# A change to a kernel

A Trainium2 kernel in Tile. Each change is traced through the code before it is run; then its result is given, and at the end why.

## The inputs

The reference program's inputs, by name, type and shape:

~~~text
L0_attn_x: float32 [16, 256, 128]
L0_attn_W_in: float32 [128, 256]
L0_attn_conv_x_w: float32 [4, 1, 128]
L0_attn_conv_x_b: float32 [128]
L0_attn_conv_z_w: float32 [4, 1, 128]
L0_attn_conv_z_b: float32 [128]
L0_attn_W_xdbl: float32 [128, 96]
L0_attn_W_dt: float32 [64, 128]
L0_attn_inv_dt: float32 [128]
L0_attn_D: float32 [128]
L0_attn_W_out: float32 [256, 128]
L0_attn_b_out: float32 [128]
L0_ffn_Wqkv: float32 [6, 128, 3072]
L0_ffn_q_scale: float32 [6, 64]
L0_ffn_k_scale: float32 [6, 64]
L0_ffn_Wo: float32 [6, 1024, 128]
L0_ffn_ln_g: float32 [6, 128]
L0_ffn_ln_b: float32 [6, 128]
L0_ffn_W1: float32 [6, 128, 682]
L0_ffn_b1: float32 [6, 682]
L0_ffn_W2: float32 [6, 341, 128]
L0_ffn_b2: float32 [6, 128]
~~~

## The kernel

This version passes the check below.

~~~python
from contextlib import ExitStack
import concourse.bass as bass
import concourse.tile as tile
from concourse import mybir
from concourse._compat import with_exitstack
from concourse.masks import make_identity
FP = mybir.dt.float32
BF = mybir.dt.bfloat16
AF = mybir.ActivationFunctionType
ALU = mybir.AluOpType
AX = mybir.AxisListType
B, L, DM = 16, 256, 128
NT = B * L
DEPTH = 6
H, DH, W = 16, 64, 32
NP = H // 2
DI = 341
CH = [(0, 128), (128, 128), (256, DI - 256)]
NS, DTR = 16, 64
G = 512
NG = NT // G
NB = L // 128
VW = DH + 1
@with_exitstack
def tile_kernel(ctx: ExitStack, tc: tile.TileContext, a, out):
    nc = tc.nc
    PSUM = bass.MemoryType.PSUM
    const = ctx.enter_context(tc.tile_pool(name="const", bufs=1))
    wts = ctx.enter_context(tc.tile_pool(name="wts", bufs=1))
    p = ctx.enter_context(tc.tile_pool(name="at", bufs=1))
    ff = ctx.enter_context(tc.tile_pool(name="ff", bufs=1))
    mb = ctx.enter_context(tc.tile_pool(name="mb", bufs=1))
    ps = ctx.enter_context(tc.tile_pool(name="ps", bufs=3, space=PSUM))
    ps1 = ctx.enter_context(tc.tile_pool(name="ps1", bufs=2, space=PSUM))
    def psum(name):
        return ps.tile([128, 1024], FP, name=name, tag="ps")
    def bank(name):
        return ps1.tile([128, G], FP, name=name, tag="ps1")
    xT = const.tile([128, B, L + 1], FP, name="xT")
    nc.gpsimd.memset(xT[64:128, :, 0:1], 0.0)
    halves = ((slice(0, 64), 0), (slice(64, 128), 1))
    sT = const.tile([128, NT], FP, name="sT")
    x_rows = a["x"].rearrange("(n p) d -> p n d", p=128)
    out_rows = out.rearrange("(n p) d -> p n d", p=128)
    ident = const.tile([128, 128], FP, name="ident")
    make_identity(nc, ident)
    mhalf = const.tile([128, 2 * H], FP, name="mhalf")
    nc.gpsimd.memset(mhalf, -0.5)
    mask_f = p.tile([128, 2, 64], FP, name="mask_f")
    nc.gpsimd.dma_start(out=mask_f, in_=a["mask"])
    mask = const.tile([128, 2, 64], BF, name="mask")
    nc.vector.tensor_copy(mask, mask_f)
    ident_h = const.tile([128, 128], BF, name="ident_h")
    nc.vector.tensor_copy(ident_h, ident)
    rot = const.tile([128, NB, 4, DH], FP, name="rot")
    nc.gpsimd.dma_start(out=rot, in_=a["rot"])
    lnp = const.tile([128, 2, DEPTH], FP, name="lnp")
    nc.gpsimd.dma_start(out=lnp, in_=a["ln"])
    b1 = const.tile([128, DEPTH, 6], FP, name="b1")
    nc.gpsimd.dma_start(out=b1, in_=a["b1"])
    b2 = const.tile([128, DEPTH], FP, name="b2")
    nc.gpsimd.dma_start(out=b2, in_=a["b2"])
    w_in = const.tile([128, 2 * DM], FP, name="w_in")
    nc.gpsimd.dma_start(out=w_in, in_=a["W_in"])
    w_xd = const.tile([128, DTR + 2 * NS], FP, name="w_xd")
    nc.gpsimd.dma_start(out=w_xd, in_=a["W_xdbl"])
    w_dt = const.tile([DTR, DM], FP, name="w_dt")
    nc.gpsimd.dma_start(out=w_dt, in_=a["W_dt"])
    w_out = const.tile([128, 2, DM], FP, name="w_out")
    nc.gpsimd.dma_start(out=w_out, in_=a["W_out"].rearrange("(c p) m -> p c m", p=128))
    mp = const.tile([128, 13], FP, name="mp")
    nc.gpsimd.dma_start(out=mp, in_=a["mp"])
    wqkv_of, wo_of, ffw_of, tab_of = {}, {}, {}, {}
    def load_wqkv(layer, i):
        w = wts.tile([128, H * DH], FP, name=f"wqkv{i}")
        nc.sync.dma_start(out=w, in_=a["Wqkv"][layer, :, i * 1024 : (i + 1) * 1024])
        wqkv_of[layer, i] = w
    def load_wo(layer):
        wo = wts.tile([128, NP, DM], FP, name="wo")
        nc.sync.dma_start(out=wo, in_=a["Wo"][layer].rearrange("(c p) m -> p c m", p=128))
        wo_of[layer] = wo
    def load_ffn_weights(layer):
        w1 = wts.tile([128, 2 * DI], FP, name="w1")
        nc.sync.dma_start(out=w1, in_=a["W1"][layer])
        w2 = wts.tile([128, 3, DM], FP, name="w2")
        for c, (c0, n) in enumerate(CH):
            nc.sync.dma_start(out=w2[0:n, c, :], in_=a["W2"][layer, c0 : c0 + n, :])
        ffw_of[layer] = w1, w2
    def load_tab(layer):
        qks = wts.tile([128, 4 * DH], FP, name="qks", bufs=2)
        nc.gpsimd.dma_start(out=qks, in_=a["qks"][layer].partition_broadcast(128))
        tab = wts.tile([128, NB, 4 * DH], FP, name="tab", bufs=2)
        nc.vector.tensor_tensor(
            tab,
            rot.rearrange("p n f d -> p n (f d)"),
            qks.unsqueeze(1).to_broadcast([128, NB, 4 * DH]),
            ALU.mult,
        )
        tab_of[layer] = tab
    def row_stats(pool, xt):
        mv = pool.tile([128, 4, 2], FP, name="mv", bufs=2)
        for i in range(4):
            st = pool.tile([128, 6], FP, name="st", bufs=2)
            nc.vector.bn_stats(st, xt[:, i, :])
            nc.vector.bn_aggr(mv[:, i, :], st)
        rstd = pool.tile([128, 4], FP, name="rstd", bufs=2)
        nc.vector.tensor_scalar_add(rstd, mv[:, :, 1], 1e-5)
        nc.gpsimd.tensor_tensor(rstd, rstd, mhalf[:, 0:4], ALU.pow)
        return mv, rstd
    def row_norm(xt, mv, rstd, name):
        pt = bank(name)
        for i in range(4):
            nc.vector.tensor_scalar(
                xt[:, i, :], xt[:, i, :], mv[:, i, 0:1], rstd[:, i : i + 1],
                ALU.subtract, ALU.mult,
            )
            nc.tensor.transpose(pt[:, i * 128 : (i + 1) * 128], xt[:, i, :], ident)
        return pt
    def load_rows(pool, g, name):
        xt = pool.tile([128, 4, DM], FP, name=name)
        nc.sync.dma_start(out=xt, in_=x_rows[:, 4 * g : 4 * g + 4, :])
        return xt
    def first_norm(g):
        xt = load_rows(ff, g, "xt")
        pt = row_norm(xt, *row_stats(ff, xt), "pt1")
        for hh, o in halves:
            nc.scalar.copy(
                xT[hh, 2 * g : 2 * g + 2, o : o + L], pt[hh].rearrange("p (s t) -> p s t", s=2)
            )
    def scan_branch():
        for g in range(NG):
            xt = load_rows(mb, g, "xt_")
            yield
            stats = row_stats(mb, xt)
            yield
            pt = row_norm(xt, *stats, "pt1")
            xg = mb.tile([128, G], FP, name="xg")
            nc.scalar.copy(xg, pt)
            yield
            cvs = []
            for half in range(2):
                pz = bank("pz")
                nc.tensor.matmul(
                    pz, w_in[:, half * 128 : (half + 1) * 128], xg, start=True, stop=True
                )
                pad = mb.tile([128, 2, L + 3], FP, name="pad")
                nc.gpsimd.memset(pad[:, :, 0:1], 0.0)
                nc.gpsimd.memset(pad[:, :, L + 1 : L + 3], 0.0)
                nc.scalar.copy(pad[:, :, 1 : L + 1], pz.rearrange("p (s t) -> p s t", s=2))
                cv = mb.tile([128, 2, L], FP, name=f"cv{half}")
                k0 = 5 * half
                nc.vector.tensor_scalar(
                    cv, pad[:, :, 0:L], mp[:, k0 : k0 + 1], mp[:, k0 + 4 : k0 + 5],
                    ALU.mult, ALU.add,
                )
                for k in range(1, 4):
                    nc.vector.scalar_tensor_tensor(
                        cv, pad[:, :, k : k + L], mp[:, k0 + k : k0 + k + 1], cv,
                        ALU.mult, ALU.add,
                    )
                cvs.append(cv.rearrange("p s t -> p (s t)"))
                yield
            for cv in cvs:
                nc.scalar.activation(cv, cv, AF.Silu)
            u, z = cvs
            yield
            pl = bank("pl")
            nc.tensor.matmul(pl[0:DTR], w_xd[:, 0:DTR], u, start=True, stop=True)
            low = mb.tile([DTR, G], FP, name="w")
            nc.scalar.copy(low, pl[0:DTR])
            yield
            pd = bank("pd")
            nc.tensor.matmul(pd, w_dt, low, start=True, stop=True)
            delta = v = mb.tile([128, G], FP, name="v")
            nc.vector.tensor_scalar(v, pd, mp[:, 10:11], mp[:, 10:11], ALU.add, ALU.add)
            e = mb.tile([128, G], FP, name="e")
            nc.scalar.activation(e, v, AF.Abs)
            nc.scalar.activation(e, e, AF.Exp, scale=-1.0)
            yield
            w = mb.tile([128, G], FP, name="w")
            nc.vector.tensor_scalar_add(w, e, 2.0)
            nc.vector.reciprocal(w, w)
            yield
            nc.gpsimd.tensor_tensor(w, w, e, ALU.mult)
            w2_ = e
            nc.gpsimd.tensor_tensor(w2_, w, w, ALU.mult)
            yield
            q = mb.tile([128, G], FP, name="q")
            nc.vector.tensor_scalar_mul(q, w2_, 1.0 / 17.0)
            for k in range(7, 0, -1):
                nc.vector.scalar_tensor_tensor(
                    q, q, 1.0 / (2 * k + 1), w2_, ALU.add, ALU.mult
                )
                if k == 4:
                    yield
            yield
            nc.vector.scalar_tensor_tensor(q, q, 1.0, w, ALU.add, ALU.mult)
            nc.vector.tensor_scalar_max(v, v, 0.0)
            nc.vector.scalar_tensor_tensor(delta, q, 2.0, v, ALU.mult, ALU.add)
            du = mb.tile([128, G], FP, name="du")
            nc.vector.tensor_tensor(du, delta, u, ALU.mult)
            nc.gpsimd.memset(delta[:, L : L + 1], 1e30)
            y = mb.tile([128, G], FP, name="xg")
            nc.vector.tensor_scalar_mul(y, u, mp[:, 11:12])
            yield
            for n in range(NS):
                pb, pc = bank("pb"), bank("pc")
                for to, col in ((pb, DTR + n), (pc, DTR + NS + n)):
                    nc.tensor.matmul(
                        to, w_xd[:, col : col + 1].to_broadcast([128, 128]), u,
                        start=True, stop=True,
                    )
                dA = mb.tile([128, G], FP, name="dA", bufs=2)
                nc.scalar.activation(dA, delta, AF.Exp, scale=-float(n + 1))
                dBu = mb.tile([128, G], FP, name="dBu")
                nc.vector.tensor_tensor(dBu, pb, du, ALU.mult)
                hs = mb.tile([128, G], FP, name="hs", bufs=2)
                nc.vector.tensor_tensor_scan(hs, dA, dBu, 0.0, ALU.mult, ALU.add)
                nc.vector.tensor_tensor(hs, pc, hs, ALU.mult)
                nc.gpsimd.tensor_tensor(y, y, hs, ALU.add)
                yield
            po = bank("po")
            nc.tensor.matmul(po, w_out[:, 0, :], y, start=True, stop=False)
            nc.tensor.matmul(po, w_out[:, 1, :], z, start=False, stop=True)
            nc.scalar.activation(
                sT[:, g * G : (g + 1) * G], po, AF.Identity, bias=mp[:, 12:13]
            )
            yield
    def feed_forward(layer, g):
        if g == 0:
            load_ffn_weights(layer)
        w1, w2 = ffw_of[layer]
        pt = bank("pt1")
        for i in range(4):
            c0 = (i % NB) * 128
            nc.tensor.transpose(
                pt[:, i * 128 : (i + 1) * 128], xT[:, 2 * g + i // NB, c0 : c0 + 128], ident
            )
        xt = ff.tile([128, 4, DM], FP, name="xt")
        nc.scalar.copy(xt, pt.rearrange("p (n d) -> p n d", n=4))
        stats = row_stats(ff, xt)
        yield
        pt = row_norm(xt, *stats, "pt1")
        xn = ff.tile([128, G], FP, name="xn")
        nc.scalar.activation(
            xn, pt, AF.Identity,
            bias=lnp[:, 1, layer : layer + 1], scale=lnp[:, 0, layer : layer + 1],
        )
        yield
        u = ff.tile([128, 3, G], FP, name="u")
        for c, (c0, n) in enumerate(CH):
            ph = psum("ph")
            for i in range(2):
                nc.tensor.matmul(
                    ph[0:n, i * G : (i + 1) * G],
                    w1[:, i * DI + c0 : i * DI + c0 + n],
                    xn,
                    start=True,
                    stop=True,
                )
            gl = ff.tile([128, G], FP, name="gl", bufs=2)
            nc.scalar.activation(
                gl[0:n], ph[0:n, G : 2 * G], AF.Gelu, bias=b1[0:n, layer, 3 + c : 4 + c]
            )
            nc.vector.scalar_tensor_tensor(
                u[0:n, c, :],
                ph[0:n, 0:G],
                b1[0:n, layer, c : c + 1],
                gl[0:n],
                ALU.add,
                ALU.mult,
            )
        yield
        po = bank("po")
        for c, (c0, n) in enumerate(CH):
            nc.tensor.matmul(po, w2[0:n, c, :], u[0:n, c, :], start=(c == 0), stop=(c == 2))
        for hh, o in halves:
            res = xT[hh, 2 * g : 2 * g + 2, o : o + L]
            nc.vector.scalar_tensor_tensor(
                res,
                po[hh].rearrange("p (s t) -> p s t", s=2),
                b2[hh, layer : layer + 1],
                res,
                ALU.add,
                ALU.add,
            )
        if layer == DEPTH - 1:
            ending.append(g)
    def end(g):
        xr = load_rows(ff, g, "xr")
        sg = ff.tile([128, 2, L], FP, name="xn")
        for hh, o in halves:
            nc.scalar.activation(sg[hh], xT[hh, 2 * g : 2 * g + 2, o : o + L], AF.Silu)
        sg = sg.rearrange("p s t -> p (s t)")
        nc.vector.tensor_tensor(sg, sg, sT[:, g * G : (g + 1) * G], ALU.mult)
        pt = bank("pt1")
        for i in range(4):
            cc = slice(i * 128, (i + 1) * 128)
            nc.tensor.transpose(pt[:, cc], sg[:, cc], ident)
        nc.vector.tensor_tensor(xr, pt.rearrange("p (n d) -> p n d", n=4), xr, ALU.add)
        nc.sync.dma_start(out=out_rows[:, 4 * g : 4 * g + 4, :], in_=xr)
    BL = B * NB
    blocks = [dict(layer=n // BL, s=n % BL // NB, blk=n % NB) for n in range(DEPTH * BL)]
    kT_of = {}
    def project(n, i):
        b = blocks[n]
        layer, s, blk = b["layer"], b["s"], b["blk"]
        if n % BL == 0:
            load_wqkv(layer, i)
            if i == 0:
                load_tab(layer)
        wq = wqkv_of[layer, i]
        xb = xT[:, s, blk * 128 : (blk + 1) * 128]
        pq = psum("pq")
        for c in range(2):
            cc = slice(c * 512, (c + 1) * 512)
            nc.tensor.matmul(pq[:, cc], xb, wq[:, cc], start=True, stop=True)
        if i == 2:
            return values(n, pq)
        sq = p.tile([128, 1024], FP, name="sq", bufs=2)
        nc.scalar.activation(sq, pq, AF.Square)
        tab = tab_of[layer]
        cos = tab[:, blk, 2 * i * DH : (2 * i + 1) * DH]
        sin = tab[:, blk, (2 * i + 1) * DH : (2 * i + 2) * DH]
        t1 = p.tile([128, 1024], FP, name="t1", bufs=5)
        nc.vector.tensor_tensor(
            t1.rearrange("p (h d) -> p h d", h=H),
            pq.rearrange("p (h d) -> p h d", h=H),
            cos.unsqueeze(1).to_broadcast([128, H, DH]),
            ALU.mult,
        )
        t2 = p.tile([128, 1024], FP, name="t2")
        nc.vector.tensor_tensor(
            t2.rearrange("p (h f d) -> p h f d", h=H, f=2),
            pq.rearrange("p (h f d) -> p h f d", h=H, f=2)[:, :, ::-1, :],
            sin.rearrange("p (f d) -> p f d", f=2)
            .unsqueeze(1)
            .to_broadcast([128, H, 2, DH // 2]),
            ALU.mult,
        )
        nc.gpsimd.tensor_tensor(t1, t1, t2, ALU.add)
        b.setdefault("sq", []).append(sq)
        b.setdefault("qk", []).append(t1)
    def values(n, pq):
        b = blocks[n]
        blk = b["blk"]
        vt = b["vt"] = p.tile([128, 2, NP * VW], FP, name="vt", bufs=2)
        v4 = vt.rearrange("p r (c d) -> p r c d", c=NP)
        nc.gpsimd.memset(v4[:, :, :, DH : DH + 1], 1.0)
        nc.scalar.copy(
            v4[:, :, :, 0:DH].rearrange("p r c d -> p c r d"),
            pq.rearrange("p (c r d) -> p c r d", c=NP, r=2),
        )
        v2 = b["v2"] = p.tile([128, 4, NP * VW], FP, name="v2", bufs=2)
        for r in range(2):
            o = r * 64
            if blk == 0:
                nc.gpsimd.memset(v2[o : o + W, 0, :], 0.0)
            else:
                before = blocks[n - 1]["vt"]
                nc.sync.dma_start(out=v2[o : o + W, 0, :], in_=before[96:128, r, :])
            nc.sync.dma_start(out=v2[o + W : o + 64, 0, :], in_=vt[0:W, r, :])
            for j in range(1, 4):
                nc.sync.dma_start(
                    out=v2[o : o + 64, j, :], in_=vt[W * (j - 1) : W * (j + 1), r, :]
                )
    def scale(n):
        b = blocks[n]
        ss = p.tile([128, 2 * H], FP, name="ss", bufs=2)
        for i in range(2):
            nc.vector.tensor_reduce(
                ss[:, i * H : (i + 1) * H],
                b["sq"][i].rearrange("p (h d) -> p h d", h=H),
                AX.X,
                ALU.add,
            )
        rn = p.tile([128, 2 * H], FP, name="rn", bufs=2)
        nc.vector.tensor_scalar_max(ss, ss, 1e-24)
        nc.gpsimd.tensor_tensor(rn, ss, mhalf, ALU.pow)
        for i in range(2):
            t3 = b["qk"][i].rearrange("p (h d) -> p h d", h=H)
            nc.gpsimd.tensor_tensor(
                t3,
                t3,
                rn[:, i * H : (i + 1) * H].unsqueeze(2).to_broadcast([128, H, DH]),
                ALU.mult,
            )
    def transposed(to, of):
        pt = psum("pt")
        for c in range(NP):
            cc = slice(c * 128, (c + 1) * 128)
            nc.tensor.transpose(pt[:, cc], of[:, cc], ident)
        nc.scalar.copy(to, pt.rearrange("p (c t) -> p c t", c=NP))
    def turn(n):
        b = blocks[n]
        s, blk = (b["layer"], b["s"]), b["blk"]
        if blk == 0:
            kT_of[s] = p.tile([128, NP, W + L], FP, name="kT", bufs=2)
            nc.gpsimd.memset(kT_of[s][:, :, 0:W], 0.0)
        b["kT"] = kT_of[s]
        b["qT"] = p.tile([128, NP, 128], FP, name="qT")
        for i in range(2):
            to = b["qT"] if i == 0 else b["kT"][:, :, W + blk * 128 : W + (blk + 1) * 128]
            transposed(to, b["qk"][i])
    def score(n):
        b = blocks[n]
        blk, qT, kT = b["blk"], b["qT"], b["kT"]
        pscore = psum("pscore")
        sc4 = pscore.rearrange("p (r c k) -> p r c k", r=2, c=NP)
        m = mask[:, 0 if blk == 0 else 1, :]
        for r in range(2):
            nc.tensor.matmul(
                sc4[:, r],
                ident_h,
                m.unsqueeze(1).to_broadcast([128, NP, 64]),
                start=True,
                stop=False,
                skip_group_check=True,
            )
        for c in range(NP):
            for j in range(4):
                jj = slice(j * W, (j + 1) * W)
                k0 = blk * 128 + j * W
                for r in range(2):
                    rr = slice(r * 64, (r + 1) * 64)
                    nc.tensor.matmul(
                        sc4[jj, r, c, :],
                        qT[rr, c, jj],
                        kT[rr, c, k0 : k0 + 64],
                        start=False,
                        stop=True,
                        skip_group_check=True,
                    )
        top = p.tile([128, H], FP, name="top", bufs=2)
        nc.vector.tensor_reduce(top, pscore.rearrange("p (h k) -> p h k", h=H), AX.X, ALU.max)
        at = b["at"] = p.tile([128, 1024], FP, name="at")
        nc.vector.tensor_tensor(
            at.rearrange("p (c r k) -> p r c k", c=NP, r=2),
            sc4,
            top.rearrange("p (r c) -> p r c", r=2).unsqueeze(3).to_broadcast([128, 2, NP, 64]),
            ALU.subtract,
        )
        nc.scalar.activation(at, at, AF.Exp, scale=8.0)
    def turn_weights(n):
        b = blocks[n]
        b["aT"] = p.tile([128, NP, 128], FP, name="aT")
        transposed(b["aT"], b["at"])
    def attend(n):
        b = blocks[n]
        aT, v2 = b["aT"], b["v2"]
        b["o"] = p.tile([128, 1024], FP, name="o")
        o5 = b["o"].rearrange("p (b c r d) -> p r b c d", b=2, c=4, r=2)
        den = p.tile([128, 2, 2, 4], FP, name="den", bufs=2)
        for r in range(2):
            rr = slice(r * 64, (r + 1) * 64)
            pav = psum("pav")
            av4 = pav.rearrange("p (b x) -> p b x", b=2)[:, :, 0 : 4 * VW].rearrange(
                "p b (c d) -> p b c d", c=4
            )
            for c in range(NP):
                for j in range(4):
                    jj = slice(j * W, (j + 1) * W)
                    nc.tensor.matmul(
                        av4[jj, c // 4, c % 4, :],
                        aT[rr, c, jj],
                        v2[rr, j, c * VW : (c + 1) * VW],
                        start=True,
                        stop=True,
                    )
            nc.vector.reciprocal(den[:, r].unsqueeze(3), av4[:, :, :, DH : DH + 1])
            nc.vector.tensor_tensor(
                o5[:, r],
                av4[:, :, :, 0:DH],
                den[:, r].unsqueeze(3).to_broadcast([128, 2, 4, DH]),
                ALU.mult,
            )
    def turn_out(n):
        b = blocks[n]
        b["oT"] = p.tile([128, NP, 128], FP, name="oT")
        transposed(b["oT"], b["o"])
    def close(n):
        b = blocks[n]
        if n % BL == 0:
            load_wo(b["layer"])
        wo = wo_of[b["layer"]]
        pw = bank("pw")
        for c in range(NP):
            nc.tensor.matmul(
                pw[:, 0:128],
                wo[:, c, :],
                b["oT"][:, c, :],
                start=(c == 0),
                stop=(c == NP - 1),
            )
        t0 = b["blk"] * 128
        for hh, o in halves:
            res = xT[hh, b["s"], t0 + o : t0 + o + 128]
            nc.vector.tensor_tensor(res, pw[hh, 0:128], res, ALU.add)
    scan, feeds, ending = scan_branch(), [], []
    def feed():
        if feeds:
            try:
                next(feeds[0])
            except StopIteration:
                feeds.pop(0)
    last = DEPTH * BL - 1
    for n in range(-3, last + 1):
        if -3 <= n <= 4:
            first_norm(n + 3)
        def do(step, ahead, *args):
            if 0 <= n + ahead <= last:
                step(n + ahead, *args)
        do(turn_weights, 0)
        do(score, 1)
        do(project, 3, 0)
        do(attend, 0)
        for _ in range(2 if n % 12 == 0 else 1):
            next(scan, None)
        do(project, 3, 1)
        do(turn_out, 0)
        do(project, 1, 2)
        do(turn, 2)
        feed()
        do(close, 0)
        do(scale, 3)
        if n >= 0 and n % 4 == 3:
            feeds.append(feed_forward(blocks[n]["layer"], n % BL // 4))
    for _ in scan:
        pass
    while feeds:
        feed()
    for g in ending:
        end(g)
def _constants():
    import numpy as np
    f = np.float32
    row, key = np.arange(128)[:, None] % W, np.arange(64)[None, :]
    seen = (key >= row) & (key <= row + W)
    first = seen & ((np.arange(128)[:, None] >= W) | (key >= W))
    mask = np.where(np.stack([first, seen], 1), f(0), f(-1e30)).astype(f)
    half = np.arange(0, DH, 2, dtype=f)
    inv_freq = f(1) / f(10000) ** (half / f(DH))
    t = np.arange(L, dtype=f)
    freqs = t[:, None] * inv_freq[None, :]
    freqs = np.concatenate([freqs, freqs], -1)
    base = (half + f(0.4 * DH)) / f(1.4 * DH)
    power = (t - f(L // 2)) / f(W // 2)
    scale = base[None, :] ** power[:, None]
    scale = np.concatenate([scale, scale], -1)
    cos, sin = np.cos(freqs), np.sin(freqs)
    sin = np.concatenate([-sin[:, : DH // 2], sin[:, DH // 2 :]], -1)
    inv = f(1) / scale
    rot = np.stack([cos * scale, sin * scale, cos * inv, sin * inv], 1).astype(f)
    rot = rot.reshape(NB, 128, 4, DH).transpose(1, 0, 2, 3)
    return np.ascontiguousarray(mask), np.ascontiguousarray(rot)
def _laid_out(i):
    import numpy as np
    def n(name):
        return np.asarray(i[name])
    mask, rot = _constants()
    qs, ks = n("L0_ffn_q_scale"), n("L0_ffn_k_scale")
    def halves_swapped(s):
        return np.concatenate([s[:, DH // 2 :], s[:, : DH // 2]], -1)
    b1 = np.zeros((128, DEPTH, 6), np.float32)
    for part in range(2):
        for c, (c0, m) in enumerate(CH):
            at = part * DI + c0
            b1[:m, :, 3 * part + c] = n("L0_ffn_b1")[:, at : at + m].T
    mp = [n("L0_attn_conv_x_w")[:, 0, :].T, n("L0_attn_conv_x_b")[:, None]]
    mp += [n("L0_attn_conv_z_w")[:, 0, :].T, n("L0_attn_conv_z_b")[:, None]]
    mp += [n(f"L0_attn_{k}")[:, None] for k in ("inv_dt", "D", "b_out")]
    arrays = {
        "x": n("L0_attn_x").reshape(NT, DM),
        "W_in": n("L0_attn_W_in"),
        "W_xdbl": n("L0_attn_W_xdbl"),
        "W_dt": n("L0_attn_W_dt"),
        "W_out": n("L0_attn_W_out"),
        "mp": np.concatenate(mp, 1),
        "Wqkv": n("L0_ffn_Wqkv"),
        "Wo": n("L0_ffn_Wo"),
        "W1": n("L0_ffn_W1"),
        "W2": n("L0_ffn_W2"),
        "qks": np.concatenate([qs, halves_swapped(qs), ks, halves_swapped(ks)], 1),
        "ln": np.stack([n("L0_ffn_ln_g").T, n("L0_ffn_ln_b").T], 1),
        "b1": b1,
        "b2": n("L0_ffn_b2").T,
        "mask": mask,
        "rot": rot,
    }
    return {k: np.ascontiguousarray(v) for k, v in arrays.items()}
def kernel(**inputs):
    import concourse.bacc as bacc
    from concourse.bass_utils import run_bass_kernel_spmd as run
    nc = bacc.Bacc("TRN2", target_bir_lowering=False, num_devices=1)
    arrays = _laid_out(inputs)
    aps = {
        k: nc.dram_tensor(f"in_{k}", v.shape, mybir.dt.from_np(v.dtype), kind="ExternalInput").ap()
        for k, v in arrays.items()
    }
    out = nc.dram_tensor("out", (NT, DM), FP, kind="ExternalOutput").ap()
    with tile.TileContext(nc) as tc:
        tile_kernel(tc, aps, out)
    r = run(nc, [{f"in_{k}": v for k, v in arrays.items()}], core_ids=[0])
    return r.results[0]["out"].reshape(B, L, DM)
~~~

## The check

Each version is built for the chip and then run in the instruction-level simulator with its race detector on. The run must end, and the outputs must be finite and agree with the reference within bounds. A version can fail by a data race, a semaphore race, a deadlock, NaN or inf, wrong values, a read of memory that it has not written, or a refusal by the build. The simulator fills memory that was never written with NaN and refuses most reads of bytes that still belong to an earlier tile. Tile gives a tile its slot at its first write; tiles of one tag take their slots in the order in which the code first writes them, while other ready work may be reordered; a deadlock over slots is found when the kernel is built.

## Change 1, to the kernel above

~~~diff
--- before.py
+++ after.py
@@ -30,12 +30,15 @@
     p = ctx.enter_context(tc.tile_pool(name="at", bufs=1))
     ff = ctx.enter_context(tc.tile_pool(name="ff", bufs=1))
     mb = ctx.enter_context(tc.tile_pool(name="mb", bufs=1))
-    ps = ctx.enter_context(tc.tile_pool(name="ps", bufs=3, space=PSUM))
-    ps1 = ctx.enter_context(tc.tile_pool(name="ps1", bufs=2, space=PSUM))
-    def psum(name):
-        return ps.tile([128, 1024], FP, name=name, tag="ps")
+    psx = ctx.enter_context(tc.tile_pool(name="psx", bufs=2, space=PSUM))
+    psy = ctx.enter_context(tc.tile_pool(name="psy", bufs=1, space=PSUM))
+    psz = ctx.enter_context(tc.tile_pool(name="psz", bufs=2, space=PSUM))
+    def two_x(name):
+        return psx.tile([128, 1024], FP, name=name, tag="x")
+    def two_y(name):
+        return psy.tile([128, 1024], FP, name=name, tag="y")
     def bank(name):
-        return ps1.tile([128, G], FP, name=name, tag="ps1")
+        return psz.tile([128, G], FP, name=name, tag="z")
     xT = const.tile([128, B, L + 1], FP, name="xT")
     nc.gpsimd.memset(xT[64:128, :, 0:1], 0.0)
     halves = ((slice(0, 64), 0), (slice(64, 128), 1))
@@ -108,12 +111,17 @@
         nc.gpsimd.tensor_tensor(rstd, rstd, mhalf[:, 0:4], ALU.pow)
         return mv, rstd
     def row_norm(xt, mv, rstd, name):
-        pt = bank(name)
+        normed(xt, mv, rstd)
+        return turned(xt, name)
+    def normed(xt, mv, rstd):
         for i in range(4):
             nc.vector.tensor_scalar(
                 xt[:, i, :], xt[:, i, :], mv[:, i, 0:1], rstd[:, i : i + 1],
                 ALU.subtract, ALU.mult,
             )
+    def turned(xt, name):
+        pt = bank(name)
+        for i in range(4):
             nc.tensor.transpose(pt[:, i * 128 : (i + 1) * 128], xt[:, i, :], ident)
         return pt
     def load_rows(pool, g, name):
@@ -240,16 +248,19 @@
         nc.scalar.copy(xt, pt.rearrange("p (n d) -> p n d", n=4))
         stats = row_stats(ff, xt)
         yield
-        pt = row_norm(xt, *stats, "pt1")
+        normed(xt, *stats)
+        yield
+        pt = turned(xt, "pt1")
         xn = ff.tile([128, G], FP, name="xn")
         nc.scalar.activation(
             xn, pt, AF.Identity,
             bias=lnp[:, 1, layer : layer + 1], scale=lnp[:, 0, layer : layer + 1],
         )
         yield
+        yield
         u = ff.tile([128, 3, G], FP, name="u")
         for c, (c0, n) in enumerate(CH):
-            ph = psum("ph")
+            ph = two_y("ph") if c == 1 else two_x("ph")
             for i in range(2):
                 nc.tensor.matmul(
                     ph[0:n, i * G : (i + 1) * G],
@@ -270,6 +281,7 @@
                 ALU.add,
                 ALU.mult,
             )
+        yield
         yield
         po = bank("po")
         for c, (c0, n) in enumerate(CH):
@@ -286,6 +298,7 @@
             )
         if layer == DEPTH - 1:
             ending.append(g)
+        yield
     def end(g):
         xr = load_rows(ff, g, "xr")
         sg = ff.tile([128, 2, L], FP, name="xn")
@@ -301,8 +314,16 @@
         nc.sync.dma_start(out=out_rows[:, 4 * g : 4 * g + 4, :], in_=xr)
     BL = B * NB
     blocks = [dict(layer=n // BL, s=n % BL // NB, blk=n % NB) for n in range(DEPTH * BL)]
-    kT_of = {}
-    def project(n, i):
+    vts = [const.tile([128, 2, NP, VW], FP, name=f"vt{i}") for i in range(NB)]
+    v2s = [const.tile([128, 4, NP * VW], FP, name=f"v2{i}") for i in range(NB)]
+    kTs = [const.tile([128, NP, W + L], FP, name=f"kT{i}") for i in range(2)]
+    for t in vts:
+        nc.gpsimd.memset(t[:, :, :, DH : DH + 1], 1.0)
+    for o in (0, 64):
+        nc.gpsimd.memset(v2s[0][o : o + W, 0, :], 0.0)
+    for t in kTs:
+        nc.gpsimd.memset(t[:, :, 0:W], 0.0)
+    def product(n, i, pq):
         b = blocks[n]
         layer, s, blk = b["layer"], b["s"], b["blk"]
         if n % BL == 0:
@@ -311,25 +332,29 @@
                 load_tab(layer)
         wq = wqkv_of[layer, i]
         xb = xT[:, s, blk * 128 : (blk + 1) * 128]
-        pq = psum("pq")
         for c in range(2):
             cc = slice(c * 512, (c + 1) * 512)
             nc.tensor.matmul(pq[:, cc], xb, wq[:, cc], start=True, stop=True)
-        if i == 2:
-            return values(n, pq)
+        return pq
+    def project(n, i):
+        pq = blocks[n]["pq"] = product(n, i, two_x("pq"))
         sq = p.tile([128, 1024], FP, name="sq", bufs=2)
         nc.scalar.activation(sq, pq, AF.Square)
-        tab = tab_of[layer]
+        blocks[n].setdefault("sq", []).append(sq)
+    def rotate(n, i):
+        b = blocks[n]
+        blk, pq = b["blk"], b["pq"]
+        tab = tab_of[b["layer"]]
         cos = tab[:, blk, 2 * i * DH : (2 * i + 1) * DH]
         sin = tab[:, blk, (2 * i + 1) * DH : (2 * i + 2) * DH]
-        t1 = p.tile([128, 1024], FP, name="t1", bufs=5)
+        t1 = p.tile([128, 1024], FP, name="t1", bufs=4)
         nc.vector.tensor_tensor(
             t1.rearrange("p (h d) -> p h d", h=H),
             pq.rearrange("p (h d) -> p h d", h=H),
             cos.unsqueeze(1).to_broadcast([128, H, DH]),
             ALU.mult,
         )
-        t2 = p.tile([128, 1024], FP, name="t2")
+        t2 = p.tile([128, 1024], FP, name="t2", bufs=2)
         nc.vector.tensor_tensor(
             t2.rearrange("p (h f d) -> p h f d", h=H, f=2),
             pq.rearrange("p (h f d) -> p h f d", h=H, f=2)[:, :, ::-1, :],
@@ -339,25 +364,22 @@
             ALU.mult,
         )
         nc.gpsimd.tensor_tensor(t1, t1, t2, ALU.add)
-        b.setdefault("sq", []).append(sq)
         b.setdefault("qk", []).append(t1)
-    def values(n, pq):
+    def values(n):
         b = blocks[n]
         blk = b["blk"]
-        vt = b["vt"] = p.tile([128, 2, NP * VW], FP, name="vt", bufs=2)
-        v4 = vt.rearrange("p r (c d) -> p r c d", c=NP)
-        nc.gpsimd.memset(v4[:, :, :, DH : DH + 1], 1.0)
+        pq = product(n, 2, two_x("pq"))
+        vt = vts[blk]
         nc.scalar.copy(
-            v4[:, :, :, 0:DH].rearrange("p r c d -> p c r d"),
+            vt[:, :, :, 0:DH].rearrange("p r c d -> p c r d"),
             pq.rearrange("p (c r d) -> p c r d", c=NP, r=2),
         )
-        v2 = b["v2"] = p.tile([128, 4, NP * VW], FP, name="v2", bufs=2)
+        vt = vt.rearrange("p r c d -> p r (c d)")
+        v2 = v2s[blk]
         for r in range(2):
             o = r * 64
-            if blk == 0:
-                nc.gpsimd.memset(v2[o : o + W, 0, :], 0.0)
-            else:
-                before = blocks[n - 1]["vt"]
+            if blk:
+                before = vts[blk - 1].rearrange("p r c d -> p r (c d)")
                 nc.sync.dma_start(out=v2[o : o + W, 0, :], in_=before[96:128, r, :])
             nc.sync.dma_start(out=v2[o + W : o + 64, 0, :], in_=vt[0:W, r, :])
             for j in range(1, 4):
@@ -374,39 +396,30 @@
                 AX.X,
                 ALU.add,
             )
-        rn = p.tile([128, 2 * H], FP, name="rn", bufs=2)
+        rn = b["rn"] = p.tile([128, 2 * H], FP, name="rn", bufs=3)
         nc.vector.tensor_scalar_max(ss, ss, 1e-24)
         nc.gpsimd.tensor_tensor(rn, ss, mhalf, ALU.pow)
-        for i in range(2):
-            t3 = b["qk"][i].rearrange("p (h d) -> p h d", h=H)
-            nc.gpsimd.tensor_tensor(
-                t3,
-                t3,
-                rn[:, i * H : (i + 1) * H].unsqueeze(2).to_broadcast([128, H, DH]),
-                ALU.mult,
-            )
-    def transposed(to, of):
-        pt = psum("pt")
+        t3 = b["qk"][1].rearrange("p (h d) -> p h d", h=H)
+        nc.gpsimd.tensor_tensor(
+            t3, t3, rn[:, H : 2 * H].unsqueeze(2).to_broadcast([128, H, DH]), ALU.mult
+        )
+    def transposed(to, of, pt):
         for c in range(NP):
             cc = slice(c * 128, (c + 1) * 128)
             nc.tensor.transpose(pt[:, cc], of[:, cc], ident)
         nc.scalar.copy(to, pt.rearrange("p (c t) -> p c t", c=NP))
     def turn(n):
         b = blocks[n]
-        s, blk = (b["layer"], b["s"]), b["blk"]
-        if blk == 0:
-            kT_of[s] = p.tile([128, NP, W + L], FP, name="kT", bufs=2)
-            nc.gpsimd.memset(kT_of[s][:, :, 0:W], 0.0)
-        b["kT"] = kT_of[s]
-        b["qT"] = p.tile([128, NP, 128], FP, name="qT")
-        for i in range(2):
-            to = b["qT"] if i == 0 else b["kT"][:, :, W + blk * 128 : W + (blk + 1) * 128]
-            transposed(to, b["qk"][i])
+        blk = b["blk"]
+        kT = b["kT"] = kTs[b["s"] % 2]
+        qT = b["qT"] = p.tile([128, NP, 128], FP, name="qT")
+        transposed(qT, b["qk"][0], two_y("pt"))
+        transposed(kT[:, :, W + blk * 128 : W + (blk + 1) * 128], b["qk"][1], two_x("pt"))
     def score(n):
         b = blocks[n]
         blk, qT, kT = b["blk"], b["qT"], b["kT"]
-        pscore = psum("pscore")
-        sc4 = pscore.rearrange("p (r c k) -> p r c k", r=2, c=NP)
+        pscore = two_y("pscore")
+        sc4 = b["sc4"] = pscore.rearrange("p (r c k) -> p r c k", r=2, c=NP)
         m = mask[:, 0 if blk == 0 else 1, :]
         for r in range(2):
             nc.tensor.matmul(
@@ -431,53 +444,73 @@
                         stop=True,
                         skip_group_check=True,
                     )
-        top = p.tile([128, H], FP, name="top", bufs=2)
-        nc.vector.tensor_reduce(top, pscore.rearrange("p (h k) -> p h k", h=H), AX.X, ALU.max)
+        top = p.tile([128, 2, NP], FP, name="top", bufs=2)
+        nc.vector.tensor_reduce(
+            top.rearrange("p r c -> p (r c)"),
+            pscore.rearrange("p (h k) -> p h k", h=H),
+            AX.X,
+            ALU.max,
+        )
+        nb = b["nb"] = p.tile([128, 2, NP], FP, name="nb", bufs=2)
+        nc.vector.scalar_tensor_tensor(
+            nb, top, -1.0, b["rn"][:, 0:H].rearrange("p (c r) -> p r c", r=2),
+            ALU.mult, ALU.mult,
+        )
+    def soften(n):
+        b = blocks[n]
         at = b["at"] = p.tile([128, 1024], FP, name="at")
-        nc.vector.tensor_tensor(
-            at.rearrange("p (c r k) -> p r c k", c=NP, r=2),
-            sc4,
-            top.rearrange("p (r c) -> p r c", r=2).unsqueeze(3).to_broadcast([128, 2, NP, 64]),
-            ALU.subtract,
-        )
-        nc.scalar.activation(at, at, AF.Exp, scale=8.0)
+        for h in range(H):
+            c, r = h // 2, h % 2
+            nc.scalar.activation(
+                at[:, h * 64 : (h + 1) * 64], b["sc4"][:, r, c, :], AF.Exp,
+                bias=b["nb"][:, r, c : c + 1], scale=b["rn"][:, h : h + 1],
+            )
     def turn_weights(n):
         b = blocks[n]
         b["aT"] = p.tile([128, NP, 128], FP, name="aT")
-        transposed(b["aT"], b["at"])
+        transposed(b["aT"], b["at"], two_x("pt"))
     def attend(n):
         b = blocks[n]
-        aT, v2 = b["aT"], b["v2"]
-        b["o"] = p.tile([128, 1024], FP, name="o")
-        o5 = b["o"].rearrange("p (b c r d) -> p r b c d", b=2, c=4, r=2)
-        den = p.tile([128, 2, 2, 4], FP, name="den", bufs=2)
-        for r in range(2):
-            rr = slice(r * 64, (r + 1) * 64)
-            pav = psum("pav")
-            av4 = pav.rearrange("p (b x) -> p b x", b=2)[:, :, 0 : 4 * VW].rearrange(
-                "p b (c d) -> p b c d", c=4
-            )
-            for c in range(NP):
-                for j in range(4):
-                    jj = slice(j * W, (j + 1) * W)
+        aT, v2 = b["aT"], v2s[b["blk"]]
+        o = b["o"] = p.tile([128, 1024], FP, name="o")
+        den = p.tile([128, H], FP, name="den", bufs=2)
+        pav, pav2 = two_x("pav"), bank("pav2")
+        av = pav.rearrange("p (b x) -> p b x", b=2)[:, :, 0 : 7 * VW].rearrange(
+            "p b (c d) -> p b c d", c=7
+        )
+        av2 = pav2[:, 0 : 2 * VW].rearrange("p (c d) -> p c d", c=2)
+        for c in (7, 0, 1, 2, 3, 4, 5, 6):
+            for j in range(4):
+                jj = slice(j * W, (j + 1) * W)
+                for r in range(2):
+                    rr = slice(r * 64, (r + 1) * 64)
+                    h = 2 * c + r
                     nc.tensor.matmul(
-                        av4[jj, c // 4, c % 4, :],
+                        av2[jj, h - 14, :] if h >= 14 else av[jj, h // 7, h % 7, :],
                         aT[rr, c, jj],
                         v2[rr, j, c * VW : (c + 1) * VW],
                         start=True,
                         stop=True,
                     )
-            nc.vector.reciprocal(den[:, r].unsqueeze(3), av4[:, :, :, DH : DH + 1])
-            nc.vector.tensor_tensor(
-                o5[:, r],
-                av4[:, :, :, 0:DH],
-                den[:, r].unsqueeze(3).to_broadcast([128, 2, 4, DH]),
-                ALU.mult,
-            )
+        nc.vector.reciprocal(den[:, 14:16].unsqueeze(2), av2[:, :, DH : DH + 1])
+        nc.vector.tensor_tensor(
+            o[:, 896:1024].rearrange("p (c d) -> p c d", c=2),
+            av2[:, :, 0:DH],
+            den[:, 14:16].unsqueeze(2).to_broadcast([128, 2, DH]),
+            ALU.mult,
+        )
+        den4 = den[:, 0:14].rearrange("p (b c) -> p b c", b=2).unsqueeze(3)
+        nc.vector.reciprocal(den4, av[:, :, :, DH : DH + 1])
+        nc.vector.tensor_tensor(
+            o[:, 0:896].rearrange("p (b c d) -> p b c d", b=2, c=7),
+            av[:, :, :, 0:DH],
+            den4.to_broadcast([128, 2, 7, DH]),
+            ALU.mult,
+        )
     def turn_out(n):
         b = blocks[n]
         b["oT"] = p.tile([128, NP, 128], FP, name="oT")
-        transposed(b["oT"], b["o"])
+        transposed(b["oT"], b["o"], two_y("pt"))
     def close(n):
         b = blocks[n]
         if n % BL == 0:
@@ -496,6 +529,7 @@
         for hh, o in halves:
             res = xT[hh, b["s"], t0 + o : t0 + o + 128]
             nc.vector.tensor_tensor(res, pw[hh, 0:128], res, ALU.add)
+        blocks[n] = None
     scan, feeds, ending = scan_branch(), [], []
     def feed():
         if feeds:
@@ -504,33 +538,43 @@
             except StopIteration:
                 feeds.pop(0)
     last = DEPTH * BL - 1
-    for n in range(-3, last + 1):
-        if -3 <= n <= 4:
-            first_norm(n + 3)
-        def do(step, ahead, *args):
-            if 0 <= n + ahead <= last:
-                step(n + ahead, *args)
-        do(turn_weights, 0)
-        do(score, 1)
-        do(project, 3, 0)
-        do(attend, 0)
-        for _ in range(2 if n % 12 == 0 else 1):
+    with tc.manual_schedule():
+        for g in range(2):
+            first_norm(g)
+        for n in range(-3, last + 1):
+            if 0 <= n + 3 <= 5:
+                first_norm(n + 5)
+            def do(step, ahead, *args):
+                if 0 <= n + ahead <= last:
+                    step(n + ahead, *args)
+            do(scale, 2)
+            do(turn_weights, 0)
+            do(score, 1)
+            do(project, 3, 0)
+            do(soften, 1)
+            do(rotate, 3, 0)
+            do(attend, 0)
             next(scan, None)
-        do(project, 3, 1)
-        do(turn_out, 0)
-        do(project, 1, 2)
-        do(turn, 2)
-        feed()
-        do(close, 0)
-        do(scale, 3)
-        if n >= 0 and n % 4 == 3:
-            feeds.append(feed_forward(blocks[n]["layer"], n % BL // 4))
-    for _ in scan:
-        pass
-    while feeds:
-        feed()
-    for g in ending:
-        end(g)
+            feed()
+            do(project, 3, 1)
+            do(rotate, 3, 1)
+            do(turn_out, 0)
+            do(values, 1)
+            do(turn, 2)
+            feed()
+            if n % 4 == 0:
+                next(scan, None)
+            do(close, 0)
+            if ending:
+                end(ending.pop(0))
+            if n >= 0 and n % 4 == 3:
+                feeds.append(feed_forward(n // BL, n % BL // 4))
+        for _ in scan:
+            pass
+        while feeds:
+            feed()
+        for g in ending:
+            end(g)
 def _constants():
     import numpy as np
     f = np.float32
@@ -550,6 +594,7 @@
     cos, sin = np.cos(freqs), np.sin(freqs)
     sin = np.concatenate([-sin[:, : DH // 2], sin[:, DH // 2 :]], -1)
     inv = f(1) / scale
+    inv = f(8) * inv
     rot = np.stack([cos * scale, sin * scale, cos * inv, sin * inv], 1).astype(f)
     rot = rot.reshape(NB, 128, 4, DH).transpose(1, 0, 2, 3)
     return np.ascontiguousarray(mask), np.ascontiguousarray(rot)
~~~

### Trace

1. Hunks in order.
 - Pools become `psx` (2 tiles of two banks), `psy` (1 of two), `psz` (2 of one).
 - `row_norm` splits into `normed` and `turned`. `feed_forward` gains yields and takes `ph` from x, y, x.
 - `vts`, `v2s`, `kTs` become fixed tensors with one-time memsets. `project` splits into `product`, `project`, `rotate`, `values`; `t1` has 4 slots, `t2` has 2.
 - `scale` keeps `rn` (3 slots) and scales only k. `score` makes `nb`; `soften` does 16 exps with pointer bias and scale.
 - `attend` packs 14 heads into `pav` and 2 into `pav2`, with r innermost. `close` clears `blocks[n]`.
 - The main loop moves under `tc.manual_schedule()`, `end` moves into the loop, and the k tables gain a factor 8.

2. PSUM space. 2·2 + 1·2 + 2·1 = 8 banks, exactly the eight present.

3. SBUF space, bytes per partition.
 - const: xT 16448, sT 16384, small tables 6412, vts 8320, v2s 16640, kTs 18432 = 82636.
 - wts: 12288 + 4096 + 2728 + 1536 + 2048 + 4096 = 26792.
 - at: mask_f 512, sq 8192, t1 16384, t2 8192, ss 256, rn 384, five 4096 tiles 20480, top, nb and den 384 = 54784.
 - ff: 144 + 2048·3 + 6144 + 4096 = 16528.
 - mb: 144 + 2048·2 + 2072 + 4096 + 2048·5 + 4096 + 2048 + 4096 = 30888.
 - Total 211628. Rounding to 32 bytes adds about 180, giving 211808 against about 212,800. The passing version is 256 lower, since `rn` and `nb` grow by 128 each, while `t1` loses the 4096 that `t2` gains. It fits by about 1,000.

4. x and y slots in an in-order schedule. Does `pscore` (y, one slot) survive until `soften`? Between `do(score, 1)` and `do(soften, 1)` stands only `project(n+3, 0)`, which takes x. Then `rotate` finishes that `pq` before `attend` takes x. `feed` runs after `rotate(…, 0)` and again after `turn`, with no y tile open. Each `bank` tile is used up inside one step. No slot cycle appears.

5. SBUF slots. `t1`: at n=0, block 2 holds two and block 3 takes two; `turn(2)` reads block 2's before n=1 writes block 4's. Four suffice. `sq`: `scale(2)` opens iteration 0, before `project(3, 0)` writes. `rn`: blocks n+1 and n+2 are live, 2 of 3.

6. First trips. n=-3 projects block 0 after groups 0 and 1 are normed. `scale(0)` comes at n=-2 and `turn(0)` follows. `values(0)` and `score(0)` run at n=-1, `attend(0)` at n=0. `first_norm(n+5)` covers groups 2 to 7 for n=-3..2; block 8 is projected only at n=5. Every read has a writer.

7. Fixed tensors. `values(n+1)` writes `v2s[blk]` of the other parity from `attend(n)`'s read, and `attend(n-1)` is already traced. For blk 1, `vts[0]` comes from the preceding iteration. `v2s[0][o:o+W, 0]` stays zero because blk 0 writes only from `o + W`. `kTs[s % 2]` for s+2 is turned at n=2s+2, after the last score at n=2s. `blocks[n] = None` hits nothing later: feeds use `n // BL`.

8. Feed timing. Calls 1 to 8 fall two per iteration: appended at n=3, the residual is call 7 at n=7, the pop call 8. The next append follows at n=7. For g=7 of a layer the residual lands at relative n=35, while next-layer blocks 28 onward are projected from n=57. Order holds.

9. `end` against `sT`. The scan has 8·30 = 240 steps. By n=167 there were 171+42 = 213 calls, past the 30 needed by group 0. At n=191 it is 195+48 = 243, all done. `end(7)` runs after the loop.

10. Score mathematics. `sc4` is raw q times normalised k times 8, from `inv = f(8) * inv`. Softmax needs rn_q·(s − top); `nb` = −top·rn with `(c r) -> p r c`, which maps head 2c+r properly. Exp writes `at[:, h * 64 …]`, the old (c r k) order. Masked −1e30·rn gives 0. Operands are [128,1] pointers in SBUF and a PSUM read by ScalarE: legal. Values agree.

11. `attend` layout. 7·65 = 455 of 512 columns, so one matmul stays in one bank. Bank 0 holds h 0..6, bank 1 h 7..13, `pav2` 14 and 15. `o[:, 0:896]` in (b c d) is h·64+d, right for `turn_out`. Each group is one matmul with start and stop, so cleared bits hurt no partial sum.

12. Question: may consecutive matmuls in `attend` run at once on one bank? For c=7, j=0 the r=0 trip reads `aT[0:64, …]` and `v2[0:64, …]` and writes `av2[0:32, 0, :]`. The r=1 trip reads partitions 64:128 and writes `av2[0:32, 1, :]`. These are row tiles 0 and 64, the same column tile, the same bank and the same quadrant, 65 fp32 columns each. c=0 repeats it in `pav` bank 0 with h 0 and 1, c=3 in h 6 (bank 0) and 7 (bank 1), which is apart; c=6, h 12 and 13, is again one bank.

13. What orders them? Both are TensorE instructions, and within one tensor queue order alone is given between two of them, with no semaphore; that is expressly insufficient across row tiles. The Trainium skill's tensor engine page says matmuls on different row groups overlap, starting about 4 ns apart. Its PSUM page says two TensorE writes from different row tiles of one tiling mode into one bank × quadrant raise `PSUM_COLLISION` at four or more columns. Ends in program order do not help, since the streams overlap.

14. Compare the removed form: `pav = psum("pav")` sat inside `for r in range(2)`, so each row tile had its own banks. `score` keeps `(r c k)`, with r=0 in one bank and r=1 in the other. Only the new `attend` mixes them. No wait or instruction separates the pair.

15. Others. `end` shares tag `xn` with a feed whose `xn` is finished by call 7. What `manual_schedule` does internally is not printed, so nothing is rested on it.

16. Weighing. Space, slots, data order and arithmetic all close. The unordered row-tile writes into one bank × quadrant in `attend` occur in every block from block 0, on every schedule. The forecast is a PSUM bank conflict; the remaining doubt is whether the check models two TensorE streams against each other.

Verdict before the run: it fails with a data race (chance of passing: 36 in 100).

### Result

The version failed with a data race.

~~~text
PsumBankConflict: PSUM bank conflict (core 0): PE WRITE(pav2_675) and the earlier PE WRITE(pav2_675) both use PSUM bank 7, partitions 0-31, and nothing orders them: the earlier instruction is PE instruction #221 and engine PE is only synchronized with PE instructions through #150. PSUM collision: two Tensor Engine matmuls from different row tiles (stationary operands at SBUF partitions 0 and 64, tiling mode 64x32) write the same PSUM bank quadrant (partitions 0-31 and 0-31) without ordering. The PE array runs different row tiles of one tiling mode concurrently; on trn2 this is NRT error 1004 (PSUM_COLLISION) at 4 or more fp32 columns per matmul and silently wrong sums at 1-2 columns.
Prior Instruction I-676 :  PE Matmult wait:S[Activation_49]>=41 out=[dt.float32@pav2_675_set:[[512, 32], [1, 65]]] in=[dt.float32@v20_115_set+455:[[2080, 64], [1, 65]], dt.float32@aT_563_set+896:[[1024, 64], [1, 32]]] start_tensor_calc=True stop_tensor_calc=True tile_size=(64, 32) tile_position=(0, 0)  update:S[PE_49]++1
Current Instruction I-677 :  PE Matmult wait:S[DMAHW5_49]>=32 out=[dt.float32@pav2_675_set+65:[[512, 32], [1, 65]]] in=[dt.float32@v20_115_set+133575:[[2080, 64], [1, 65]], dt.float32@aT_563_set+66432:[[1024, 64], [1, 32]]] start_tensor_calc=True stop_tensor_calc=True tile_size=(64, 32) tile_position=(64, 0)  update:S[PE_49]++1
~~~

## Trying a fix

Steps 12 to 14 found this. I-676 and I-677 are c=7, j=0: r=0 at tile_position (0, 0), r=1 at (64, 0), 65 columns each in `pav2_675`. Here each row tile gets separate banks; c=0 to 6 also mix both row tiles in the banks of `pav`.

~~~diff
--- before.py
+++ after.py
@@ -475,9 +475,9 @@
         o = b["o"] = p.tile([128, 1024], FP, name="o")
         den = p.tile([128, H], FP, name="den", bufs=2)
-        pav, pav2 = two_x("pav"), bank("pav2")
+        pav = two_x("pav")
         av = pav.rearrange("p (b x) -> p b x", b=2)[:, :, 0 : 7 * VW].rearrange(
             "p b (c d) -> p b c d", c=7
         )
-        av2 = pav2[:, 0 : 2 * VW].rearrange("p (c d) -> p c d", c=2)
+        av2 = bank("pav2")[:, 0:VW], bank("pav3")[:, 0:VW]
         for c in (7, 0, 1, 2, 3, 4, 5, 6):
             for j in range(4):
@@ -485,7 +485,6 @@
                 for r in range(2):
                     rr = slice(r * 64, (r + 1) * 64)
-                    h = 2 * c + r
                     nc.tensor.matmul(
-                        av2[jj, h - 14, :] if h >= 14 else av[jj, h // 7, h % 7, :],
+                        av2[r][jj, :] if c == 7 else av[jj, r, c, :],
                         aT[rr, c, jj],
                         v2[rr, j, c * VW : (c + 1) * VW],
@@ -493,15 +492,17 @@
                         stop=True,
                     )
-        nc.vector.reciprocal(den[:, 14:16].unsqueeze(2), av2[:, :, DH : DH + 1])
-        nc.vector.tensor_tensor(
-            o[:, 896:1024].rearrange("p (c d) -> p c d", c=2),
-            av2[:, :, 0:DH],
-            den[:, 14:16].unsqueeze(2).to_broadcast([128, 2, DH]),
-            ALU.mult,
-        )
+        for r in range(2):
+            dr = den[:, 14 + r : 15 + r]
+            nc.vector.reciprocal(dr, av2[r][:, DH : DH + 1])
+            nc.vector.tensor_tensor(
+                o[:, 896 + r * DH : 896 + (r + 1) * DH],
+                av2[r][:, 0:DH],
+                dr.to_broadcast([128, DH]),
+                ALU.mult,
+            )
         den4 = den[:, 0:14].rearrange("p (b c) -> p b c", b=2).unsqueeze(3)
         nc.vector.reciprocal(den4, av[:, :, :, DH : DH + 1])
         nc.vector.tensor_tensor(
-            o[:, 0:896].rearrange("p (b c d) -> p b c d", b=2, c=7),
+            o[:, 0:896].rearrange("p (c b d) -> p b c d", b=2, c=7),
             av[:, :, :, 0:DH],
             den4.to_broadcast([128, 2, 7, DH]),
~~~

Bank r of `pav` now takes only row tile r, and the two c=7 heads get one z tile each, so within one `attend` no bank sees both row tiles. The pattern `(c b d)` keeps head 2c+r at its place in `o`. Both z slots are needed at once, but every earlier z tile is used up within its step, so no slot cycle follows. PSUM stays at eight banks. The main doubt is a second fault that the first one hid. Chance of passing: 85 in 100.

The patched version passed the check.

The run confirms that separate banks for the two row tiles remove the conflict and that the rest passes the check; the patched version was not run on a chip. The patch cures the fault. It keeps the head packing in `pav` but takes both z slots in `attend`, so no other `bank` tile can be open until a tail head is read, and it adds two Vector instructions per block. `score` needs no mending.

## Why change 1 failed

The rule that decides is on the Trainium skill's PSUM page: TensorE writes from different row tiles of one tiling mode into one bank × quadrant must be ordered, and queue order does not do that. Before the change, the loop over r stood outside, with a fresh `psum("pav")` for each r.

A chip can meet this fault: the PSUM page measured error 1004 for such overlapping writes at four or more fp32 columns per matmul.

The trace in hindsight. The forecast was right. Step 12 decided it by naming both row tiles in one bank and quadrant; step 13 supplied the rule.

Step 14 is false in "No wait or instruction separates the pair": I-677 carries `wait:S[DMAHW5_49]>=32`. That wait is for a DMA and does not order it after I-676, so the finding stands.

The byte sum recounts to 211628, the scan to 8·30 = 240 steps. The doubt in step 16, whether two TensorE streams are checked against each other, is settled by the message. The failing version reached the simulator, so the build found no fault in space or slots. Its run stopped at the conflict; the patched version ran to the end and passed, which bears out the data order and score arithmetic of steps 6 to 10 in the lines that it keeps.

To carry over. When a change repacks PSUM outputs of matmuls whose operands start at different partitions (here 0 and 64), work out bank and quadrant for each row tile, and keep different row tiles of one tiling mode out of one bank × quadrant unless something other than queue order separates the writes; a bank for each row tile is the simple way.
